# A change to a kernel

A Trainium2 kernel in raw Bass. Each change is traced through the code before it is run; then its result is given, and at the end why.

## The inputs

From the reference program:

~~~python
kernel_name = 'mk_decoder_postln_d1_seqx_r8_ad8b84'
~~~

The reference program's inputs, by name, type and shape:

~~~text
x: float32 [4, 256, 256]
itok_BxS_13_99985: int32 [4, 256]
ctx_2048: float32 [4, 256, 256]
L0_attn_q_a_w: float32 [192, 256]
L0_attn_q_a_ln_w: float32 [192]
L0_attn_q_b_w: float32 [3072, 192]
L0_attn_kv_a_w: float32 [128, 256]
L0_attn_kv_a_ln_w: float32 [64]
L0_attn_kv_b_w: float32 [4096, 64]
L0_attn_o_w: float32 [256, 2048]
L0_ffn_w_gate: float32 [16, 256]
L0_ffn_wg: float32 [16, 256, 176]
L0_ffn_wu: float32 [16, 256, 176]
L0_ffn_wd: float32 [16, 176, 256]
L0_ffn_sg: float32 [256, 352]
L0_ffn_su: float32 [256, 352]
L0_ffn_sd: float32 [352, 256]
~~~

## The kernel

This version passes the check below. Parts that the changes do not touch are left out, as marked.

~~~python
from contextlib import ExitStack
import concourse.bass as bass
from concourse import mybir
ALU = mybir.AluOpType
ACT = mybir.ActivationFunctionType
AX = mybir.AxisListType.X
F32 = mybir.dt.float32
F16 = mybir.dt.float16
BF16 = mybir.dt.bfloat16
I32 = mybir.dt.int32
U32 = mybir.dt.uint32
P = 128
BATCH, SEQ, D = 4, 256, 256
TOKENS = BATCH * SEQ
TILES = TOKENS // P
TPB = SEQ // P
DC = D // P
HEADS, NOPE, ROPE, VD = 16, 128, 64, 128
QHD = NOPE + ROPE
SCALE = float(QHD) ** -0.5
QR, KR = 192, 64
QC = QR // 2
HD = KR + ROPE
QG = 4
GROUPS = HEADS // QG
CTX = 4
CTX_STEP = 12500 // CTX
EXPERTS, TOPK, INNER = 16, 4, 176
HALF = INNER // 2
SHARED = 2
GU = 2 * INNER
RMS_EPS, LN_EPS = 1e-6, 1e-5
MASKED = -1e30
SLOT_TILES = (TOKENS * TOPK + EXPERTS * (P - 1)) // P
def decoder_layer(nc, xT, x, ids, wqkvT, qlnw, kvlnw, qnope, qpeT, kvb, woT, cosT, sinT, ctxT,
                  wgateT, wgu, wd, out):
    x2_dram = nc.dram_tensor("x2_dram", (TOKENS, D), F32, kind="Internal").ap()
    table = nc.dram_tensor("table", (EXPERTS * TOKENS, 1), U32, kind="Internal").ap()
    y_dram = nc.dram_tensor("y_dram", (SLOT_TILES * P, D), F32, kind="Internal").ap()
    with ExitStack() as ctx:
        def sb(name, shape, dt=F32):
            return ctx.enter_context(nc.sbuf_tensor(name, shape, dt))
        def sem(name):
            return ctx.enter_context(nc.semaphore(name))
        bank = [ctx.enter_context(nc.psum_tensor(f"bank{i}", [P, 512], F32)) for i in range(8)]
        ident = sb("ident", [P, P])
# ... lines 47 to 50 left out
        iota16 = sb("iota16", [P, EXPERTS])
        region = sb("region", [P, EXPERTS])
        before = sb("before", [P, EXPERTS, EXPERTS])
# ... lines 54 to 62 left out
        w_out = sb("w_out", [P, HEADS // 2, D])
        w_ctx = sb("w_ctx", [P, DC, CTX * D])
        w_gate = sb("w_gate", [P, DC, EXPERTS])
        w_gu = sb("w_gu", [P, DC, EXPERTS + SHARED, GU])
        area = sb("area", [P, (EXPERTS + SHARED) * 2 * D])
        w_down = area[0:HALF, :].rearrange("p (e c d) -> p e c d", e=EXPERTS + SHARED, c=2)
        raw_q = area[:, 0:HEADS * QR].rearrange("p (h r) -> p h r", h=HEADS)
        raw_kv = area[:, HEADS * QR:HEADS * (QR + 2 * KR)].rearrange("p (h t r) -> p h t r", h=HEADS, t=2)
# ... lines 71 to 85 stand in the diff
        k_t = sb("k_t", [P, SEQ])
        q_row_mem = sb("q_row_mem", [P, TPB * HEADS * HD])
        q_t_mem = sb("q_t_mem", [P, HEADS * SEQ])
        o_row_mem = sb("o_row_mem", [P, TPB * HEADS * KR])
        probs_mem = sb("probs_mem", [P, 3 * 3 * P])
        def carve(mem, parts):
            at, views = 0, []
            for width, pattern, sizes in parts:
                views.append(mem[:, at:at + width].rearrange(pattern, **sizes))
# ... lines 95 to 100 stand in the diff
        o_t, = carve(probs_mem, [(HEADS // 2 * P, "p (c t) -> p c t", dict(c=HEADS // 2))])
        pair = "p (r d) -> p r d", dict(r=2)
# ... lines 103 to 109 stand in the diff
            (SLOT_TILES * EXPERTS, "p (s e) -> p s e", dict(s=SLOT_TILES))])
        onehots, = carve(q_row_mem, [(TILES * TOPK * EXPERTS, "p (n e) -> p n e", dict(e=EXPERTS))])
        xs, e_xt, e_gate, e_act, e_act_t, ys, s_xt = carve(q_t_mem, [
            (XR * D, "p (r d) -> p r d", dict(r=XR)), (4 * P, "p (r c t) -> p r c t", dict(r=2, c=2)),
            (2 * INNER, *pair), (2 * INNER, *pair), (4 * P, "p (r c t) -> p r c t", dict(r=2, c=2)),
            (YR * D, "p (r d) -> p r d", dict(r=YR)), (DC * P, "p (c t) -> p c t", dict(c=DC))])
        e_act_t = e_act_t[0:HALF]
# ... lines 117 to 124 stand in the diff
        stats = sb("stats", [P, TPB, 6])
# ... lines 126 to 132 left out
        logits = sb("logits", [P, TILES, EXPERTS])
        top = sb("top", [P, TILES, 8])
        top_i = sb("top_i", [P, TILES, 8], U32)
        top_f = sb("top_f", [P, TILES, TOPK])
        onehot = sb("onehot", [P, 2, TOPK, EXPERTS])
# ... lines 138 to 140 left out
        placed = sb("placed", [P, 2, TOPK, EXPERTS])
        slot_f = sb("slot_f", [P, TILES, TOPK])
# ... lines 143 to 152 left out
        tile_expert = sb("tile_expert", [P, SLOT_TILES], I32)
        shift = sb("shift", [P, EXPERTS])
        y_slot = sb("y_slot", [P, TILES, TOPK], U32)
        tile_block = sb("tile_block", [P, SLOT_TILES], I32)
        shifted = sb("shifted", [P, TILES, EXPERTS])
        soft_sum = sb("soft_sum", [P, TILES])
        soft_inv = sb("soft_inv", [P, TILES])
# ... lines 160 to 166 stand in the diff
        in_rope = sem("in_rope")
# ... lines 168 to 208 left out
        phi_done = sem("phi_done")
        plo_done = sem("plo_done")
        pv_done = sem("pv_done")
        inv_done = sem("inv_done")
        onorm_done = sem("onorm_done")
        oturn_done = sem("oturn_done")
        ot_done = sem("ot_done")
        oproj_done = sem("oproj_done")
        r1_done = sem("r1_done")
        r1_stat = sem("r1_stat")
        r1_mom = sem("r1_mom")
        r1_eps = sem("r1_eps")
        r1_rstd = sem("r1_rstd")
# ... lines 222 to 233 left out
        r2_mom = sem("r2_mom")
        r2_eps = sem("r2_eps")
        r2_rstd = sem("r2_rstd")
# ... lines 237 to 242 left out
        route_step = sem("route_step")
        chosen_done = sem("chosen_done")
        seen_done = sem("seen_done")
# ... lines 246 to 251 stand in the diff
        s_xt_done = sem("s_xt_done")
# ... lines 253 to 258 left out
        s_sum_done = sem("s_sum_done")
# ... lines 260 to 281 left out
        r3_eps = sem("r3_eps")
# ... lines 283 to 316 stand in the diff
        def weave(long, short):
            long, short = list(long), list(short)
            done = 0
            for i, step in enumerate(long):
                yield step
                upto = (i + 1) * len(short) // len(long)
# ... lines 323 to 349 stand in the diff
                if name in steps:
                    steps[name](b, i)
        block = ctx.enter_context(nc.Block())
        @block.sync
        def _(sp):
            xt_v = xT.rearrange("(c p) t -> p c t", p=P)
            sp.dma_start(x_t[:, :, :], xt_v[:, :, 0:SEQ]).then_inc(in_xt, 16)
            sp.dma_start(w_qkv[:, :, :], wqkvT.rearrange("(c p) n -> p c n", p=P)).then_inc(in_wqkv, 16)
            sp.dma_start(w_qn[:, :], qlnw.partition_broadcast(P)).then_inc(in_norms, 16)
# ... lines 359 to 375 left out
            sp.dma_start(w_down, wd.rearrange("e (c p) d -> p e c d", p=HALF)).then_inc(in_wdown, 16)
            def next_x(b, h):
                if h == 0 and b + 1 < BATCH:
                    sp.wait_ge(qkv_done, TPB * (b + 1))
                    sp.dma_start(x_t[:, :, :], xt_v[:, :, (b + 1) * SEQ:(b + 2) * SEQ]).then_inc(in_xt, 16)
            def x2_store(b, j):
                n = TPB * b + j
                sp.wait_ge(x2_done, n + 1)
                sp.dma_start(x2_dram[n * P:(n + 1) * P, :], rows[:, n, :]).then_inc(x2_stored[n], 16)
# ... lines 385 to 409 stand in the diff
        def _(pool):
            pool.memset(zero_table[:, :], 0).then_inc(const_made, 1)
            pool.memset(ident[:, :], 0.0).then_inc(eye_made, 1)
# ... lines 413 to 416 left out
            pool.tensor_copy(ident16[:, :], ident[:, :]).then_inc(eye_made, 1)
# ... lines 418 to 468 left out
            def rstd_of(mom, eps, inverse, j, n):
                pool.wait_ge(mom, n + 1)
                pool.tensor_scalar(var_eps[:, j, :], moments[:, j, 1:2], LN_EPS, None, ALU.add)\
                    .then_inc(eps, 1)
                pool.wait_ge(eps, n + 1)
                pool.tensor_tensor(rstd[:, j, :], var_eps[:, j, :], minus_half[:, 0:1], ALU.pow)\
                    .then_inc(inverse, 1)
            def route(b, j):
                n = TPB * b + j
                pool.wait_ge(slot_done, n + 1)
                pool.wait_ge(table_zeroed, 16)
                for k in range(TOPK):
                    pool.indirect_dma_start(out=table, out_offset=bass.IndirectOffsetOnAxis(ap=slot[:, n, k:k + 1], axis=0),
                                            in_=token_id[:, n:n + 1], in_offset=None).then_inc(scattered, 16)
            def gather_x(s):
                if s >= SLOT_TILES:
                    return
# ... lines 486 to 502 stand in the diff
                    return
                if n == 0:
                    for r in range(YR):
                        pool.wait_ge(y_stored[r], 16 * len(range(r, SLOT_TILES, YR)))
                    pool.wait_ge(y_slot_done, 1)
                if TOPK * (n - 1) > 0:
                    pool.wait_ge(sum_step, TOPK * (n - 1))
                for k in range(TOPK):
                    pool.indirect_dma_start(out=back[:, n % 2, k, :], out_offset=None, in_=y_dram,
                                            in_offset=bass.IndirectOffsetOnAxis(ap=y_slot[:, n, k:k + 1], axis=0))\
                        .then_inc(back_in[n % 2], 16)
            def combine(b, n):
                if n == 0:
                    combine_gather(0)
# ... lines 517 to 525 stand in the diff
                n = TPB * b + j
# ... lines 527 to 532 left out
            def latents_t(b, j):
# ... lines 534 to 542 left out
            def absorb(b, i):
# ... lines 544 to 550 left out
            def q_absorbed(b, jg):
# ... lines 552 to 557 left out
            def q_turned(b, jg):
# ... lines 559 to 563 left out
                act.activation(q_t[:, QG * g:QG * g + QG, j * P:(j + 1) * P], bank[2 + g % 2][:, :].rearrange("p (h t) -> p h t", h=QG), ACT.Copy).then_inc(qt_done, 1)
            def exps(b, h):
                n = HEADS * b + h
                act.wait_ge(max_done, 2 * n + 2)
# ... lines 568 to 607 stand in the diff
                n = TPB * b + j
# ... lines 609 to 611 left out
                act.activation(s_xt[:, :, :], bank[4][:, 0:D].rearrange("p (c t) -> p c t", c=DC), ACT.Copy).then_inc(s_xt_done, 1)
# ... lines 613 to 617 left out
                for s in range(SHARED):
# ... lines 619 to 621 left out
                    act.activation(s_act_t[:, s], bank[4 + s][0:HALF, 0:2 * P].rearrange("p (c t) -> p c t", c=2), ACT.Copy).then_inc(s_actt_done, 1)
            def plan(b, i):
                act.wait_ge(soft_shift, 1)
# ... lines 625 to 647 stand in the diff
                n = TPB * b + j
# ... lines 649 to 653 left out
                for c in range(DC):
                    mm = pe.matmul(bank[j][:, 0:QR + HD], x_t[:, c, j * P:(j + 1) * P], w_qkv[:, c, :],
                                   start=(c == 0), stop=(c == DC - 1))
                mm.then_inc(qkv_done, 1)
            def latents_turn(b, j):
# ... lines 659 to 670 left out
            def absorb(b, i):
# ... lines 672 to 730 left out
            def turn(b, h):
# ... lines 732 to 738 left out
                for k in range(3):
                    mm = pe.transpose(bank[3 + h % 2][:, k * P:(k + 1) * P], probs[:, n % 3, k * P:(k + 1) * P],
                                      ident[:, :])
                mm.then_inc(pturn_done, 1)
            def values(b, h):
                n = HEADS * b + h
                pe.wait_ge(phi_done, n + 1)
                pe.wait_ge(plo_done, n + 1)
                pe.wait_ge(vlo_done, TPB * (b + 1))
                if h % 2 == 0:
                    if n // 2 - 1 > 0:
                        pe.wait_ge(onorm_done, n // 2 - 1)
                o = bank[5 + (h // 2) % 2]
                for q, blocks in enumerate(((0,), (1, 2))):
# ... lines 753 to 778 stand in the diff
                mm.then_inc(done, 1)
            def ctx_product(src_t, j, done):
                for half in range(2):
                    for c in range(DC):
# ... lines 783 to 793 stand in the diff
                pe.wait_ge(r1_done, TPB * (b + 1))
# ... lines 795 to 813 stand in the diff
                for c in range(DC):
# ... lines 815 to 820 stand in the diff
                at = D + EXPERTS
                pe.matmul(bank[4 + j][:, at:at + EXPERTS], earlier[:, :], chosen[:, n, :], start=True, stop=False)
                pe.matmul(bank[4 + j][:, at:at + EXPERTS], ones[:, :], seen[:, n, :], start=False, stop=True)\
                    .then_inc(rank_done, 1)
            def shared(b, j):
# ... lines 826 to 835 left out
                for c in range(DC):
                    mm = pe.transpose(bank[4][:, c * P:(c + 1) * P], rows[:, n, c * P:(c + 1) * P], ident[:, :])
# ... lines 838 to 841 left out
                for s in range(SHARED):
                    for c in range(DC):
                        mm = pe.matmul(bank[6 + s][:, 0:GU], s_xt[:, c, :], w_gu[:, c, EXPERTS + s, :],
                                       start=(c == 0), stop=(c == DC - 1))
                    mm.then_inc(s_gu_done, 1)
                for s in range(SHARED):
# ... lines 848 to 850 left out
                    for c in range(2):
                        mm = pe.transpose(bank[4 + s][0:HALF, c * P:(c + 1) * P], s_act[:, s, c * HALF:(c + 1) * HALF],
                                          ident[:, :])
                    mm.then_inc(s_turn_done, 1)
                pe.wait_ge(s_actt_done, 2 * n + 2)
                for k in range(2 * SHARED):
                    s, c = k // 2, k % 2
                    mm = pe.matmul(bank[6][:, 0:D], s_act_t[:, s, c, :], w_down[:, EXPERTS + s, c, :],
                                   start=(k == 0), stop=(k == 2 * SHARED - 1))
                mm.then_inc(s_down_done, 1)
            def plan(b, i):
                pe.wait_ge(seen_done, TILES)
# ... lines 863 to 907 stand in the diff
                dve.wait_ge(in_ids, 16)
# ... lines 909 to 921 left out
            def norm(b, j):
# ... lines 923 to 948 left out
            def q_rope(b, jg):
# ... lines 950 to 954 left out
                half = ROPE // 2
                q = bank[g % 2][:, :].rearrange("p (h d) -> p h d", h=QG)
                def table(t, a, w):
# ... lines 958 to 962 left out
            def maxima(b, h):
# ... lines 964 to 967 left out
                for q, (at, w) in enumerate(((0, P), (P, 2 * P))):
                    dve.tensor_reduce(neg_max[:, n % 3, q:q + 1], bank[h % 3][:, at:at + w], AX, ALU.max,
                                          negate=True).then_inc(max_done, 1)
# ... lines 971 to 979 stand in the diff
                    return
                n = HEADS * b + h
                pair = n // 2
                o = bank[5 + (h // 2) % 2][:, 0:4 * (KR + 1)].rearrange("p (h q r) -> p h q r", h=2, q=2)
                dve.wait_ge(pv_done, n + 1)
                if 2 * TPB * b > 0:
                    dve.wait_ge(oturn_done, 2 * TPB * b)
                if pair - 1 > 0:
                    dve.wait_ge(onorm_done, pair - 1)
# ... lines 989 to 992 left out
                dve.tensor_tensor(dst, o[:, :, :, 0:KR], inv, ALU.mult).then_inc(onorm_done, 1)
# ... lines 994 to 999 left out
                dve.tensor_scalar(dst, src, moments[:, j, 0:1], rstd[:, j, :], ALU.subtract, ALU.mult).then_inc(done, 1)
# ... lines 1001 to 1007 stand in the diff
            def x1_norm(b, j):
# ... lines 1009 to 1014 left out
            def up(b, j):
                n = TPB * b + j
                if n == 0:
                    dve.wait_ge(masks_step, 7)
                dve.wait_ge(up_done, n + 1)
                if n - 1 > 0:
                    dve.wait_ge(silu_done, n - 1)
                if n - 1 > 0:
                    dve.wait_ge(a_done, n - 1)
                dve.tensor_scalar(picked[:, j, :], expert_cols(0), picks[:, n, 0:1], None, ALU.mult).then_inc(pick_step, 1)
                for e in range(1, CTX):
                    if CTX * n + e > 0:
# ... lines 1027 to 1032 stand in the diff
                    dve.wait_ge(aturn_done, n - 1)
                dve.tensor_tensor(a_row[:, j, :], gated[:, j, :], picked[:, j, :], ALU.mult).then_inc(a_done, 1)
            def down(b, j):
                n = TPB * b + j
                dve.wait_ge(down_done, n + 1)
                dve.wait_ge(x1_done, n + 1)
                for e in range(CTX):
                    if CTX * n + e > 0:
                        dve.wait_ge(sel_step, CTX * n + e)
                    dve.scalar_tensor_tensor(out=res[:, j, :], in0=expert_cols(e), scalar=picks[:, n, e:e + 1],
                                                 in1=res[:, j, :],
                                                 op0=ALU.mult, op1=ALU.add).then_inc(sel_step, 1)
                dve.wait_ge(sel_step, CTX * (n + 1))
                stats_of(r2_stat, r2_mom, j, n, res[:, j, :])
# ... lines 1047 to 1072 stand in the diff
                dve.wait_ge(place_done, n + 1)
# ... lines 1074 to 1080 stand in the diff
                for s in range(SHARED):
# ... lines 1082 to 1084 left out
                    dve.tensor_tensor(s_act[:, s, :], bank[6 + s][:, INNER:GU], s_gate[:, s, :], ALU.mult).then_inc(s_act_done, 1)
                dve.wait_ge(s_down_done, n + 1)
                dve.wait_ge(x2_stored[n], 16)
                dve.tensor_tensor(rows[:, n, :], bank[6][:, 0:D], rows[:, n, :], ALU.add).then_inc(s_sum_done, 1)
            def plan(b, i):
                step = [0]
                def then(ins):
                    step[0] += 1
                    ins.then_inc(plan_step, 1)
                    dve.wait_ge(plan_step, step[0])
# ... lines 1095 to 1140 left out
                dve.tensor_reduce(soft_sum[:, :], shifted[:, :, :], AX, ALU.add).then_inc(soft_step, 1)
                dve.wait_ge(soft_step, 1)
                dve.reciprocal(soft_inv[:, :], soft_sum[:, :]).then_inc(soft_step, 1)
# ... lines 1144 to 1155 stand in the diff
                dve.tensor_copy(e_act_t[:, s % 2],
                                    bank[4 + s % 2][0:HALF, 0:2 * P].rearrange("p (c t) -> p c t", c=2)).then_inc(e_actt_done, 1)
            def combine(b, n):
# ... lines 1159 to 1161 left out
                dve.wait_ge(back_in[j], 16 * TOPK * (n // 2 + 1))
                dve.wait_ge(s_sum_done, n + 1)
                for k in range(TOPK):
                    if TOPK * n + k > 0:
                        dve.wait_ge(sum_step, TOPK * n + k)
                    dve.scalar_tensor_tensor(out=rows[:, n, :], in0=back[:, j, k, :], scalar=weight[:, n, k:k + 1],
                                                 in1=rows[:, n, :], op0=ALU.mult, op1=ALU.add).then_inc(sum_step, 1)
                dve.wait_ge(sum_step, TOPK * (n + 1))
                stats_of(r3_stat, r3_mom, j, n, rows[:, n, :])
                if n >= 2:
# ... lines 1172 to 1180 stand in the diff
    from concourse.bass_utils import run_bass_kernel_spmd
    a = {k: np.asarray(v) for k, v in inputs.items()}
    qb = a["L0_attn_q_b_w"].reshape(HEADS, QHD, QR)
    inv = np.float32(1.0) / np.float32(10000.0) ** (np.arange(0, ROPE, 2, dtype=np.float32) / np.float32(ROPE))
# ... lines 1185 to 1219 left out
~~~

## The check

Each version is built for the chip and then run in the instruction-level simulator with its race detector on. The run must end, and the outputs must be finite and agree with the reference within bounds. A version can fail by a data race, a semaphore race, a deadlock, NaN or inf, wrong values, a read of memory that it has not written, or a refusal by the build. The simulator fills memory that was never written with NaN and refuses most reads of bytes that still belong to an earlier tile. The race detector takes semaphore waits and drains, with what follows from them, as order. Queue order serves between TensorE's matmuls and transposes, except in the row-tile case below; on another engine it does not order a compute instruction's write after an earlier compute instruction's read, whatever the distance. It also counts as data races, when nothing orders them, two engines on one PSUM bank and 32-partition quadrant, reads included; two matmuls from different row tiles of one tiling mode into one bank and quadrant; and two Pool instructions in which different Q7 cores both read or both write the same 16 partitions, the cores being counted from each operand's start partition. A wait on an engine's compute instruction covers its earlier compute instructions. Most reads of SBUF or PSUM bytes last written under another tensor's name are refused, padding included.

## Change 1, to the kernel above

~~~diff
--- before.py
+++ after.py
@@ -71,15 +71,12 @@
         raw_o = area[:, HEADS * (QR + 2 * KR):HEADS * (QR + 2 * KR + D)].rearrange("p (h d) -> p h d", h=HEADS)
         x_t = sb("x_t", [P, DC, SEQ])
         rows = sb("rows", [P, TILES, D])
-        act_junk = sb("act_junk", [P, TPB, QR + KR])
         ssq = sb("ssq", [P, 2 * TPB])
         ssq_eps = sb("ssq_eps", [P, 2 * TPB])
         minus_half = sb("minus_half", [P, 2 * TPB])
         rms = sb("rms", [P, 2 * TPB])
         qn = sb("qn", [P, TPB, QR])
         kv_row = sb("kv_row", [P, TPB, HD])
-        k_cos = sb("k_cos", [P, TPB, ROPE])
-        k_sin = sb("k_sin", [P, TPB, ROPE])
         v_hi = sb("v_hi", [P, TPB, KR + 2], F16)
         v_lo = sb("v_lo", [P, TPB, KR + 2], F16)
         qn_t = sb("qn_t", [QC, 2, SEQ])
@@ -95,6 +92,9 @@
                 at += width
             return views
         q_row, = carve(q_row_mem, [(TPB * HEADS * HD, "p (j h d) -> p j h d", dict(j=TPB, h=HEADS))])
+        act_junk, k_cos, k_sin = carve(q_row_mem, [
+            (TPB * (QR + KR), "p (j r) -> p j r", dict(j=TPB)), (TPB * ROPE, "p (j r) -> p j r", dict(j=TPB)),
+            (TPB * ROPE, "p (j r) -> p j r", dict(j=TPB))])
         q_t, = carve(q_t_mem, [(HEADS * SEQ, "p (h t) -> p h t", dict(h=HEADS))])
         o_row, = carve(o_row_mem, [(TPB * HEADS * KR, "p (j o) -> p j o", dict(j=TPB))])
         probs, = carve(probs_mem, [(9 * P, "p (r k) -> p r k", dict(r=3))])
@@ -103,7 +103,7 @@
         picked, gated, a_row, s_act_t = carve(o_row_mem, [(2 * D, *pair)] * 3 + [
             (4 * P, "p (s c t) -> p s c t", dict(s=2, c=2))])
         s_act_t = s_act_t[0:HALF]
-        XR, YR = 4, 3
+        XR, YR, IR = 5, 3, 8
         back, fin, s_gate, s_act, begun = carve(q_row_mem, [
             (2 * TOPK * D, "p (r k d) -> p r k d", dict(r=2, k=TOPK)), (2 * D, *pair),
             (2 * INNER, *pair), (2 * INNER, *pair),
@@ -117,8 +117,8 @@
         q_cos = sb("q_cos", [P, 2, QG, ROPE])
         q_sin = sb("q_sin", [P, 2, QG, ROPE])
         neg_max = sb("neg_max", [P, 3, TPB])
-        p_hi = sb("p_hi", [P, 2, 3 * P], F16)
-        p_lo = sb("p_lo", [P, 2, 3 * P], F16)
+        p_hi = sb("p_hi", [P, 3, 3 * P], F16)
+        p_lo = sb("p_lo", [P, 3, 3 * P], F16)
         inv_sum = sb("inv_sum", [P, 2, 2 * TPB])
         res = sb("res", [P, TPB, D])
         turned = sb("turned", [P, TPB, DC, P])
@@ -160,7 +160,7 @@
         soft_top = sb("soft_top", [P, TILES, TOPK])
         weight = sb("weight", [P, TILES, TOPK])
         zero_table = full[:, :, :].rearrange("p e n -> p (e n)").bitcast(U32)
-        idx = sb("idx", [P, XR, 1], U32)
+        idx = sb("idx", [P, IR, 1], U32)
         in_xt = sem("in_xt")
         in_wqkv = sem("in_wqkv")
         in_norms = sem("in_norms")
@@ -246,6 +246,7 @@
         rank_done = sem("rank_done")
         place_done = sem("place_done")
         placed_done = sem("placed_done")
+        slotf_done = sem("slotf_done")
         slot_done = sem("slot_done")
         scattered = sem("scattered")
         s_xturn_done = sem("s_xturn_done")
@@ -283,34 +284,39 @@
         r3_rstd = sem("r3_rstd")
         fin_done = sem("fin_done")
         x2_stored = [sem(f"x2_stored{n}") for n in range(TILES)]
-        idx_in = [sem(f"idx_in{r}") for r in range(XR)]
+        idx_in = [sem(f"idx_in{r}") for r in range(IR)]
         xs_in = [sem(f"xs_in{r}") for r in range(XR)]
         y_stored = [sem(f"y_stored{r}") for r in range(YR)]
         back_in = [sem(f"back_in{r}") for r in range(2)]
         fin_stored = [sem(f"fin_stored{r}") for r in range(2)]
-        def core_order(b):
-            for h in range(HEADS + 3):
-                if h < HEADS:
-                    yield "scores", b, h
-                if 2 <= h < HEADS + 2:
-                    yield "turn", b, h - 2
-                if h >= 3:
-                    yield "values", b, h - 3
-        def front_order(b):
-            yield "qkv", b, 0
-            yield "qkv", b, 1
-            yield "norm", b, 0
-            yield "norm", b, 1
-            for j in range(TPB):
-                for g in range(GROUPS + 1):
-                    if g < GROUPS:
-                        yield "qproj", b, (j, g)
-                    if g >= 1:
-                        yield "qturn", b, (j, g - 1)
-        def back_order(b):
-            for step in ("oproj", "x1", "up", "down", "x2", "route"):
-                for j in range(TPB):
-                    yield step, b, j
+        def core_order(b, tail=()):
+            for h in range(HEADS + 6):
+                for behind, step in enumerate(("scores", "exp", None, "turn", "low", "values", "out")):
+                    if step and 0 <= h - behind < HEADS:
+                        yield step, b, h - behind
+                yield from (step for at, step in tail if at == h)
+        def front_tail(b):
+            return [(HEADS + 1, ("qkv", b, 0)), (HEADS + 1, ("qkv", b, 1)),
+                    (HEADS + 4, ("norm", b, 0)), (HEADS + 4, ("norm", b, 1))]
+        def qproj_order(b):
+            groups = [(j, g) for j in range(TPB) for g in range(GROUPS)]
+            return [("qproj", b, jg) for jg in groups], [("qturn", b, jg) for jg in groups]
+        def back_and_front(b):
+            q, t = qproj_order(b + 1)
+            yield from (("oturn", b, (0, 0)), ("oturn", b, (0, 1)), ("fturn", b + 1, 0), ("oproj", b, 0),
+                        ("oturn", b, (1, 0)), ("oturn", b, (1, 1)), ("fturn", b + 1, 1), q[0], ("oproj", b, 1),
+                        ("x1", b, 0), q[1], ("x1turn", b, 0), ("x1", b, 1), t[0], ("up", b, 0), ("x1turn", b, 1),
+                        q[2], ("act", b, 0), t[1], ("up", b, 1), q[3], ("aturn", b, 0), ("act", b, 1), t[2],
+                        ("down", b, 0), ("aturn", b, 1), q[4], t[3], ("down", b, 1), q[5], ("x2", b, 0), t[4],
+                        ("x2turn", b, 0), ("x2", b, 1), q[6], ("gate", b, 0), ("x2turn", b, 1), t[5],
+                        ("gate", b, 1), q[7], ("rank", b, 0), t[6], ("rank", b, 1), t[7])
+        def back_alone(b):
+            yield from (("oturn", b, (0, 0)), ("oturn", b, (0, 1)), ("oproj", b, 0),
+                        ("oturn", b, (1, 0)), ("oturn", b, (1, 1)), ("oproj", b, 1),
+                        ("x1", b, 0), ("x1turn", b, 0), ("up", b, 0), ("x1", b, 1), ("x1turn", b, 1),
+                        ("act", b, 0), ("up", b, 1), ("aturn", b, 0), ("act", b, 1), ("down", b, 0),
+                        ("aturn", b, 1), ("down", b, 1), ("x2", b, 0), ("x2turn", b, 0), ("gate", b, 0),
+                        ("x2", b, 1), ("x2turn", b, 1), ("gate", b, 1), ("rank", b, 0), ("rank", b, 1))
         def shared_order(b):
             for j in range(TPB):
                 yield "shared", b, j
@@ -323,27 +329,30 @@
                 yield from short[done:upto]
                 done = upto
         def order():
-            front = list(front_order(0))
-            yield from front[:4]
+            yield from ((step, 0, j) for step in ("qkv", "norm", "fturn") for j in range(TPB))
             yield "absorb", 0, 0
-            yield from front[4:]
+            q, t = qproj_order(0)
+            yield from (step for i in range(len(q) + 2) for step in q[i:i + 1] + t[i - 2:i - 1] if i >= 2 or step in q)
             for b in range(BATCH):
-                yield from core_order(b)
                 if b + 1 < BATCH:
-                    yield from weave(front_order(b + 1), back_order(b))
+                    yield from core_order(b, front_tail(b + 1))
+                    yield from back_and_front(b)
                 else:
-                    yield from back_order(b)
+                    yield from core_order(b)
+                    yield from back_alone(b)
             yield "plan", 0, 0
             for b in range(SHARED_EARLY):
                 yield from shared_order(b)
-            yield from ((("e_x", 0, s) if k == 0 else ("e_y", 0, s - 1))
-                        for s in range(SLOT_TILES + 1) for k in range(2)
-                        if (k == 0 and s < SLOT_TILES) or (k == 1 and s >= 1))
+            for s in range(SLOT_TILES + 3):
+                for behind, stage in enumerate(("e_turn", "e_gate_up", "e_act_turn", "e_down")):
+                    if 0 <= s - behind < SLOT_TILES:
+                        yield stage, 0, s - behind
             late = [step for b in range(SHARED_EARLY, BATCH) for step in shared_order(b)]
             yield from weave([("combine", 0, n) for n in range(len(late))], late)
             for n in range(len(late), TILES):
                 yield "combine", 0, n
         SHARED_EARLY = 2
+        IDX_AHEAD, X_AHEAD = 7, 4
         ORDER = list(order())
         def run(steps):
             for name, b, i in ORDER:
@@ -385,25 +394,26 @@
             def plan(b, i):
                 sp.wait_ge(plan_done, 2)
                 sp.wait_ge(scattered, 16 * TILES * TOPK)
-                idx_load(0)
-                idx_load(1)
-                idx_load(2)
+                for s in range(IDX_AHEAD):
+                    idx_load(s)
             def idx_load(s):
                 if s >= SLOT_TILES:
                     return
-                if s >= XR:
-                    sp.wait_ge(xs_in[s % XR], 16 * (s // XR))
+                if s >= IR:
+                    used = s - IR
+                    sp.wait_ge(xs_in[used % XR], 16 * (used // XR + 1))
                 block_no = sp.value_load(tile_block[0:1, s:s + 1], min_val=0, max_val=EXPERTS * TILES - 1)
-                sp.dma_start(idx[:, s % XR, :], table[bass.ds(block_no * P, P), :]).then_inc(idx_in[s % XR], 16)
-            def e_x(b, s):
-                idx_load(s + 3)
-            def e_y(b, s):
+                sp.dma_start(idx[:, s % IR, :], table[bass.ds(block_no * P, P), :]).then_inc(idx_in[s % IR], 16)
+            def e_turn(b, s):
+                idx_load(s + IDX_AHEAD)
+            def e_down(b, s):
                 sp.wait_ge(e_y_done, s + 1)
                 sp.dma_start(y_dram[s * P:(s + 1) * P, :], ys[:, s % YR, :]).then_inc(y_stored[s % YR], 16)
             def combine(b, n):
                 sp.wait_ge(fin_done, n + 1)
                 sp.dma_start(out[n * P:(n + 1) * P, :], fin[:, n % 2, :]).then_inc(fin_stored[n % 2], 16)
-            run({"scores": next_x, "x2": x2_store, "plan": plan, "e_x": e_x, "e_y": e_y, "combine": combine})
+            run({"scores": next_x, "x2": x2_store, "plan": plan, "e_turn": e_turn, "e_down": e_down,
+                 "combine": combine})
             for r in range(2):
                 sp.wait_ge(fin_stored[r], 16 * TILES // 2)
         @block.gpsimd
@@ -486,17 +496,17 @@
                 if s == 0:
                     for n in range(TILES):
                         pool.wait_ge(x2_stored[n], 16)
-                pool.wait_ge(idx_in[s % XR], 16 * (s // XR + 1))
+                pool.wait_ge(idx_in[s % IR], 16 * (s // IR + 1))
                 if s >= XR:
                     pool.wait_ge(e_turn_done, s - XR + 1)
                 pool.indirect_dma_start(out=xs[:, s % XR, :], out_offset=None, in_=x2_dram,
-                                        in_offset=bass.IndirectOffsetOnAxis(ap=idx[:, s % XR, :], axis=0))\
+                                        in_offset=bass.IndirectOffsetOnAxis(ap=idx[:, s % IR, :], axis=0))\
                     .then_inc(xs_in[s % XR], 16)
             def plan(b, i):
-                gather_x(0)
-                gather_x(1)
-            def e_x(b, s):
-                gather_x(s + 2)
+                for s in range(X_AHEAD):
+                    gather_x(s)
+            def e_turn(b, s):
+                gather_x(s + X_AHEAD)
             gathered = [0]
             def combine_gather(n):
                 if n >= TILES:
@@ -517,9 +527,9 @@
                 combine_gather(n + 1)
                 rstd_of(r3_mom, r3_eps, r3_rstd, n % 2, n)
             run({"norm": rms_of, "qproj": q_rotary,
-                 "x1": lambda b, j: rstd_of(r1_mom, r1_eps, r1_rstd, j, TPB * b + j),
-                 "x2": lambda b, j: rstd_of(r2_mom, r2_eps, r2_rstd, j, TPB * b + j),
-                 "route": route, "plan": plan, "e_x": e_x, "combine": combine})
+                 "oproj": lambda b, j: rstd_of(r1_mom, r1_eps, r1_rstd, j, TPB * b + j),
+                 "down": lambda b, j: rstd_of(r2_mom, r2_eps, r2_rstd, j, TPB * b + j),
+                 "rank": route, "plan": plan, "e_turn": e_turn, "combine": combine})
         @block.scalar
         def _(act):
             def mean_squares(b, j):
@@ -568,40 +578,42 @@
                 if n - 2 > 0:
                     act.wait_ge(pturn_done, n - 2)
                 if TPB * b > 0:
-                    act.wait_ge(oproj_done, TPB * b)
+                    act.wait_ge(oproj_done, 2 * TPB * b)
                 for q, (at, w) in enumerate(((0, P), (P, 2 * P))):
                     act.activation(probs[:, n % 3, at:at + w], bank[h % 3][:, at:at + w], ACT.Exp,
                                    bias=neg_max[:, n % 3, q:q + 1]).then_inc(exp_done, 1)
             def probs_hi(b, h):
                 n = HEADS * b + h
                 act.wait_ge(pturn_done, n + 1)
-                if n - 1 > 0:
-                    act.wait_ge(pv_done, n - 1)
-                act.activation(p_hi[:, n % 2, :], bank[3 + h % 2][:, 0:3 * P], ACT.Copy).then_inc(phi_done, 1)
-            def o_turned(b, j):
-                n = TPB * b + j
-                for half in range(2):
-                    act.wait_ge(oturn_done, 2 * n + half + 1)
-                    if n > 0:
-                        act.wait_ge(oproj_done, n)
-                    act.activation(o_t[:, 4 * half:4 * half + 4, :], bank[4 + half][:, :].rearrange("p (c t) -> p c t", c=4), ACT.Copy).then_inc(ot_done, 1)
+                if n - 2 > 0:
+                    act.wait_ge(pv_done, n - 2)
+                act.activation(p_hi[:, n % 3, :], bank[3 + h % 2][:, 0:3 * P], ACT.Copy).then_inc(phi_done, 1)
+            def o_turned(b, jh):
+                j, half = jh
+                n = TPB * b + j
+                act.wait_ge(oturn_done, 2 * n + half + 1)
+                if n > 0:
+                    act.wait_ge(oproj_done, 2 * (n - 1) + half + 1)
+                act.activation(o_t[:, 4 * half:4 * half + 4, :], bank[4 + half][:, :].rearrange("p (c t) -> p c t", c=4), ACT.Copy).then_inc(ot_done, 1)
             def turned_back(j, n, turn_done, used, done, used_n):
                 act.wait_ge(turn_done, n + 1)
                 if used_n > 0:
                     act.wait_ge(used, used_n)
                 act.activation(turned[:, j], bank[4 + j][:, 0:D].rearrange("p (c t) -> p c t", c=DC), ACT.Copy)\
                     .then_inc(done, 1)
-            def up(b, j):
+            def x1_turned(b, j):
                 n = TPB * b + j
                 turned_back(j, n, x1turn_done, gate_done, x1t_done, n - 1)
+            def gate_act(b, j):
+                n = TPB * b + j
                 act.wait_ge(pick_step, CTX * (n + 1))
                 if n - 1 > 0:
                     act.wait_ge(a_done, n - 1)
                 act.activation(gated[:, j, :], picked[:, j, :], ACT.Silu).then_inc(silu_done, 1)
-            def down(b, j):
+            def a_turned(b, j):
                 n = TPB * b + j
                 turned_back(j, n, aturn_done, up_done, at_done, n + 1)
-            def route(b, j):
+            def x2_turned(b, j):
                 n = TPB * b + j
                 turned_back(j, n, x2turn_done, down_done, x2t_done, n + 1)
             def shared(b, j):
@@ -625,23 +637,25 @@
                 act.activation(shifted[:, :, :], shifted[:, :, :], ACT.Exp).then_inc(soft_exp, 1)
                 act.wait_ge(soft_shift, 2)
                 act.activation(soft_top[:, :, :], soft_top[:, :, :], ACT.Exp).then_inc(soft_exp, 1)
-            def e_x(b, s):
+            def e_turn(b, s):
                 act.wait_ge(e_turn_done, s + 1)
                 if s - 1 > 0:
                     act.wait_ge(e_gu_done, s - 1)
                 act.activation(e_xt[:, s % 2], bank[s % 2][:, 0:D].rearrange("p (c t) -> p c t", c=DC), ACT.Copy).then_inc(e_xt_done, 1)
+            def e_gate_up(b, s):
                 act.wait_ge(e_gu_done, s + 1)
                 if s - 1 > 0:
                     act.wait_ge(e_act_done, s - 1)
                 act.activation(e_gate[:, s % 2, :], bank[2 + s % 2][:, 0:INNER], ACT.Silu).then_inc(e_silu_done, 1)
-            def e_y(b, s):
+            def e_down(b, s):
                 act.wait_ge(e_down_done, s + 1)
                 if s >= YR:
                     act.wait_ge(y_stored[s % YR], 16 * (s // YR))
                 act.activation(ys[:, s % YR, :], bank[6 + s % 2][:, 0:D], ACT.Copy).then_inc(e_y_done, 1)
-            run({"qkv": mean_squares, "norm": latents_t, "absorb": absorb, "qproj": q_absorbed, "qturn": q_turned,
-                 "scores": exps, "turn": probs_hi, "oproj": o_turned, "up": up, "down": down, "route": route,
-                 "shared": shared, "plan": plan, "e_x": e_x, "e_y": e_y})
+            run({"qkv": mean_squares, "fturn": latents_t, "absorb": absorb, "qproj": q_absorbed, "qturn": q_turned,
+                 "exp": exps, "turn": probs_hi, "oturn": o_turned, "x1turn": x1_turned, "act": gate_act,
+                 "aturn": a_turned, "x2turn": x2_turned,
+                 "shared": shared, "plan": plan, "e_turn": e_turn, "e_gate_up": e_gate_up, "e_down": e_down})
         @block.tensor
         def _(pe):
             def qkv(b, j):
@@ -753,26 +767,29 @@
                     at = (2 * (h % 2) + q) * (KR + 1)
                     parts = [(pp, vv, k) for k in blocks for pp, vv in ((p_hi, v_hi), (p_hi, v_lo), (p_lo, v_hi))]
                     for i, (pp, vv, k) in enumerate(parts):
-                        mm = pe.matmul(o[:, at:at + KR + 1], pp[:, n % 2, k * P:(k + 1) * P],
+                        mm = pe.matmul(o[:, at:at + KR + 1], pp[:, n % 3, k * P:(k + 1) * P],
                                        vv[:, k // 2, 0:KR + 1], start=(i == 0), stop=(i == len(parts) - 1))
                 mm.then_inc(pv_done, 1)
+            def oturn(b, jh):
+                j, half = jh
+                n = TPB * b + j
+                pe.wait_ge(onorm_done, HEADS // 2 * (b + 1))
+                if 2 * n + half - 1 > 0:
+                    pe.wait_ge(ot_done, 2 * n + half - 1)
+                for k in range(4):
+                    at = (4 * half + k) * P
+                    mm = pe.transpose(bank[4 + half][:, k * P:(k + 1) * P], o_row[:, j, at:at + P], ident[:, :])
+                mm.then_inc(oturn_done, 1)
             def oproj(b, j):
                 n = TPB * b + j
-                pe.wait_ge(onorm_done, HEADS // 2 * (b + 1))
-                for half in range(2):
-                    if 2 * n + half - 1 > 0:
-                        pe.wait_ge(ot_done, 2 * n + half - 1)
-                    for k in range(4):
-                        at = (4 * half + k) * P
-                        mm = pe.transpose(bank[4 + half][:, k * P:(k + 1) * P], o_row[:, j, at:at + P], ident[:, :])
-                    mm.then_inc(oturn_done, 1)
                 if n == 0:
                     pe.wait_ge(absorbed_o_kept, 4)
-                pe.wait_ge(ot_done, 2 * n + 2)
-                for c in range(HEADS // 2):
-                    mm = pe.matmul(bank[6 + j][:, 0:D], o_t[:, c, :], w_out[:, c, :],
-                                   start=(c == 0), stop=(c == HEADS // 2 - 1))
-                mm.then_inc(oproj_done, 1)
+                for half in range(2):
+                    pe.wait_ge(ot_done, 2 * n + half + 1)
+                    for c in range(4 * half, 4 * half + 4):
+                        mm = pe.matmul(bank[6 + j][:, 0:D], o_t[:, c, :], w_out[:, c, :],
+                                       start=(c == 0), stop=(c == HEADS // 2 - 1))
+                    mm.then_inc(oproj_done, 1)
             def turn2(src, j, done):
                 for c in range(DC):
                     mm = pe.transpose(bank[4 + j][:, c * P:(c + 1) * P], src[:, c * P:(c + 1) * P], ident[:, :])
@@ -783,11 +800,13 @@
                         mm = pe.matmul(bank[6 + half][:, :], src_t[:, j, c, :], w_ctx[:, c, half * 512:(half + 1) * 512],
                                        start=(c == 0), stop=(c == DC - 1))
                 mm.then_inc(done, 1)
-            def up(b, j):
+            def x1turn(b, j):
                 n = TPB * b + j
                 pe.wait_ge(x1_done, n + 1)
                 pe.wait_ge(ot_done, 2 * TPB * (b + 1))
                 turn2(res[:, j, :], j, x1turn_done)
+            def up(b, j):
+                n = TPB * b + j
                 pe.wait_ge(x1t_done, n + 1)
                 if n == 0:
                     pe.wait_ge(in_wctx, 16)
@@ -795,19 +814,23 @@
                 if CTX * n > 0:
                     pe.wait_ge(pick_step, CTX * n)
                 ctx_product(turned, j, up_done)
-            def down(b, j):
+            def aturn(b, j):
                 n = TPB * b + j
                 pe.wait_ge(a_done, n + 1)
                 turn2(a_row[:, j, :], j, aturn_done)
+            def down(b, j):
+                n = TPB * b + j
                 pe.wait_ge(at_done, n + 1)
                 pe.wait_ge(pick_step, CTX * TPB * (b + 1))
                 if CTX * n > 0:
                     pe.wait_ge(sel_step, CTX * n)
                 ctx_product(turned, j, down_done)
-            def route(b, j):
+            def x2turn(b, j):
                 n = TPB * b + j
                 pe.wait_ge(x2_done, n + 1)
                 turn2(rows[:, n, :], j, x2turn_done)
+            def gate(b, j):
+                n = TPB * b + j
                 pe.wait_ge(x2t_done, n + 1)
                 if n == 0:
                     pe.wait_ge(in_wgate, 16)
@@ -815,6 +838,8 @@
                     mm = pe.matmul(bank[4 + j][:, D:D + EXPERTS], turned[:, j, c, :], w_gate[:, c, :],
                                    start=(c == 0), stop=(c == DC - 1))
                 mm.then_inc(gate_done, 1)
+            def rank(b, j):
+                n = TPB * b + j
                 pe.wait_ge(chosen_done, n + 1)
                 if n > 0:
                     pe.wait_ge(seen_done, n)
@@ -863,45 +888,50 @@
                 pe.wait_ge(place_done, TILES)
                 pe.matmul(bank[7][:, 0:EXPERTS], ones[:, :], seen[:, TILES, :], start=True, stop=True)\
                     .then_inc(count_done, 1)
-            def e_x(b, s):
+            def e_turn(b, s):
                 pe.wait_ge(xs_in[s % XR], 16 * (s // XR + 1))
                 if s - 1 > 0:
                     pe.wait_ge(e_xt_done, s - 1)
                 for c in range(DC):
                     mm = pe.transpose(bank[s % 2][:, c * P:(c + 1) * P], xs[:, s % XR, c * P:(c + 1) * P], ident[:, :])
                 mm.then_inc(e_turn_done, 1)
+            expert_of = {}
+            def e_gate_up(b, s):
                 if s == 0:
                     pe.wait_ge(plan_done, 2)
-                e = pe.value_load(tile_expert[0:1, s:s + 1], min_val=0, max_val=EXPERTS - 1)
+                expert_of[s] = pe.value_load(tile_expert[0:1, s:s + 1], min_val=0, max_val=EXPERTS - 1)
                 pe.wait_ge(e_xt_done, s + 1)
                 if s - 1 > 0:
                     pe.wait_ge(e_act_done, s - 1)
                 for c in range(DC):
-                    mm = pe.matmul(bank[2 + s % 2][:, 0:GU], e_xt[:, s % 2, c, :], w_gu[:, c, bass.ds(e, 1), :],
+                    mm = pe.matmul(bank[2 + s % 2][:, 0:GU], e_xt[:, s % 2, c, :], w_gu[:, c, bass.ds(expert_of[s], 1), :],
                                    start=(c == 0), stop=(c == DC - 1))
                 mm.then_inc(e_gu_done, 1)
-            def e_y(b, s):
+            def e_act_turn(b, s):
                 pe.wait_ge(e_act_done, s + 1)
                 if s < 2:
                     pe.wait_ge(s_actt_done, 2 * TPB * SHARED_EARLY)
-                    pe.wait_ge(s_sum_done, TPB * SHARED_EARLY)
                 if s - 1 > 0:
                     pe.wait_ge(e_actt_done, s - 1)
                 for c in range(2):
                     mm = pe.transpose(bank[4 + s % 2][0:HALF, c * P:(c + 1) * P], e_act[:, s % 2, c * HALF:(c + 1) * HALF],
                                       ident[:, :])
                 mm.then_inc(e_aturn_done, 1)
-                e = pe.value_load(tile_expert[0:1, s:s + 1], min_val=0, max_val=EXPERTS - 1)
+            def e_down(b, s):
                 pe.wait_ge(e_actt_done, s + 1)
+                if s < 2:
+                    pe.wait_ge(s_sum_done, TPB * SHARED_EARLY)
                 if s - 1 > 0:
                     pe.wait_ge(e_y_done, s - 1)
                 for c in range(2):
-                    mm = pe.matmul(bank[6 + s % 2][:, 0:D], e_act_t[:, s % 2, c, :], w_down[:, bass.ds(e, 1), c, :],
+                    mm = pe.matmul(bank[6 + s % 2][:, 0:D], e_act_t[:, s % 2, c, :], w_down[:, bass.ds(expert_of[s], 1), c, :],
                                    start=(c == 0), stop=(c == 1))
                 mm.then_inc(e_down_done, 1)
-            run({"qkv": qkv, "norm": latents_turn, "absorb": absorb, "qproj": qproj, "qturn": qturn, "scores": scores,
-                 "turn": turn, "values": values, "oproj": oproj, "up": up, "down": down, "route": route,
-                 "shared": shared, "plan": plan, "e_x": e_x, "e_y": e_y})
+            run({"qkv": qkv, "fturn": latents_turn, "absorb": absorb, "qproj": qproj, "qturn": qturn, "scores": scores,
+                 "turn": turn, "values": values, "oturn": oturn, "oproj": oproj, "x1turn": x1turn, "up": up,
+                 "aturn": aturn, "down": down, "x2turn": x2turn, "gate": gate, "rank": rank,
+                 "shared": shared, "plan": plan, "e_turn": e_turn, "e_gate_up": e_gate_up, "e_act_turn": e_act_turn,
+                 "e_down": e_down})
         @block.vector
         def _(dve):
             def masks():
@@ -971,9 +1001,9 @@
             def probs_lo(b, h):
                 n = HEADS * b + h
                 dve.wait_ge(phi_done, n + 1)
-                if n - 1 > 0:
-                    dve.wait_ge(pv_done, n - 1)
-                dve.tensor_tensor(p_lo[:, n % 2, :], bank[3 + h % 2][:, 0:3 * P], p_hi[:, n % 2, :],
+                if n - 2 > 0:
+                    dve.wait_ge(pv_done, n - 2)
+                dve.tensor_tensor(p_lo[:, n % 3, :], bank[3 + h % 2][:, 0:3 * P], p_hi[:, n % 3, :],
                                       ALU.subtract).then_inc(plo_done, 1)
             def head_out(b, h):
                 if h % 2 == 0:
@@ -1001,7 +1031,7 @@
             def oproj(b, j):
                 n = TPB * b + j
                 dve.wait_ge(in_x, 16)
-                dve.wait_ge(oproj_done, n + 1)
+                dve.wait_ge(oproj_done, 2 * n + 2)
                 dve.tensor_tensor(res[:, j, :], bank[6 + j][:, 0:D], rows[:, n, :], ALU.add).then_inc(r1_done, 1)
                 dve.wait_ge(r1_done, n + 1)
                 stats_of(r1_stat, r1_mom, j, n, res[:, j, :])
@@ -1027,6 +1057,8 @@
                         dve.wait_ge(pick_step, CTX * n + e)
                     dve.scalar_tensor_tensor(out=picked[:, j, :], in0=expert_cols(e), scalar=picks[:, n, e:e + 1],
                                                  in1=picked[:, j, :], op0=ALU.mult, op1=ALU.add).then_inc(pick_step, 1)
+            def act_product(b, j):
+                n = TPB * b + j
                 dve.wait_ge(silu_done, n + 1)
                 dve.wait_ge(pick_step, CTX * (n + 1))
                 if n - 1 > 0:
@@ -1047,26 +1079,28 @@
             def x2_norm(b, j):
                 n = TPB * b + j
                 normed(r2_rstd, j, n, rows[:, n, :], res[:, j, :], x2_done)
-            def route(b, j):
-                n = TPB * b + j
-                step = [5 * n]
-                def then(ins):
-                    step[0] += 1
-                    ins.then_inc(route_step, 1)
-                    dve.wait_ge(route_step, step[0])
+            def gate(b, j):
+                n = TPB * b + j
                 dve.wait_ge(gate_done, n + 1)
                 dve.tensor_copy(logits[:, n, :], bank[4 + j][:, D:D + EXPERTS]).then_inc(logits_done, 1)
                 dve.wait_ge(logits_done, n + 1)
-                then(dve.max(top[:, n, :], logits[:, n, :]))
-                then(dve.max_index(top_i[:, n, :], top[:, n, :], logits[:, n, :]))
-                then(dve.tensor_copy(top_f[:, n, :], top_i[:, n, 0:TOPK]))
+                dve.max(top[:, n, :], logits[:, n, :]).then_inc(route_step, 1)
+                dve.wait_ge(route_step, 4 * n + 1)
+                dve.max_index(top_i[:, n, :], top[:, n, :], logits[:, n, :]).then_inc(route_step, 1)
+                dve.wait_ge(route_step, 4 * n + 2)
+                dve.tensor_copy(top_f[:, n, :], top_i[:, n, 0:TOPK]).then_inc(route_step, 1)
+                dve.wait_ge(route_step, 4 * n + 3)
                 dve.wait_ge(eye_made, 18)
-                then(dve.tensor_tensor(onehot[:, j], iota16[:, :].unsqueeze(1).broadcast_to([P, TOPK, EXPERTS]),
-                                       top_f[:, n, :].unsqueeze(2).broadcast_to([P, TOPK, EXPERTS]), ALU.is_equal))
+                dve.tensor_tensor(onehot[:, j], iota16[:, :].unsqueeze(1).broadcast_to([P, TOPK, EXPERTS]),
+                                  top_f[:, n, :].unsqueeze(2).broadcast_to([P, TOPK, EXPERTS]), ALU.is_equal)\
+                    .then_inc(route_step, 1)
+                dve.wait_ge(route_step, 4 * n + 4)
                 with nc.allow_low_precision(reason="sums of at most 8 ones are exact"):
                     dve.tensor_reduce(chosen[:, n, :], onehot[:, j].rearrange("p k e -> p e k"), AX, ALU.add).then_inc(chosen_done, 1)
                     dve.wait_ge(chosen_done, n + 1)
                     dve.tensor_tensor(seen[:, n + 1, :], seen[:, n, :], chosen[:, n, :], ALU.add).then_inc(seen_done, 1)
+            def rank(b, j):
+                n = TPB * b + j
                 dve.wait_ge(rank_done, n + 1)
                 at = D + EXPERTS
                 dve.tensor_tensor(place[:, n, :], bank[4 + j][:, at:at + EXPERTS], region[:, :], ALU.add).then_inc(place_done, 1)
@@ -1074,7 +1108,8 @@
                 dve.tensor_tensor(placed[:, j], onehot[:, j],
                                       place[:, n, :].unsqueeze(1).broadcast_to([P, TOPK, EXPERTS]), ALU.mult).then_inc(placed_done, 1)
                 dve.wait_ge(placed_done, n + 1)
-                then(dve.tensor_reduce(slot_f[:, n, :], placed[:, j], AX, ALU.add))
+                dve.tensor_reduce(slot_f[:, n, :], placed[:, j], AX, ALU.add).then_inc(slotf_done, 1)
+                dve.wait_ge(slotf_done, n + 1)
                 dve.tensor_copy(slot[:, n, :], slot_f[:, n, :]).then_inc(slot_done, 1)
             def shared(b, j):
                 n = TPB * b + j
@@ -1144,12 +1179,12 @@
                 dve.wait_ge(soft_step, 2)
                 dve.tensor_tensor(weight[:, :, :], soft_top[:, :, :],
                                       soft_inv[:, :].unsqueeze(2).broadcast_to([P, TILES, TOPK]), ALU.mult).then_inc(weight_done, 1)
-            def e_x(b, s):
+            def e_gate_up(b, s):
                 dve.wait_ge(e_silu_done, s + 1)
                 if s - 1 > 0:
                     dve.wait_ge(e_aturn_done, s - 1)
                 dve.tensor_tensor(e_act[:, s % 2, :], bank[2 + s % 2][:, INNER:GU], e_gate[:, s % 2, :], ALU.mult).then_inc(e_act_done, 1)
-            def e_y(b, s):
+            def e_act_turn(b, s):
                 dve.wait_ge(e_aturn_done, s + 1)
                 if s - 1 > 0:
                     dve.wait_ge(e_down_done, s - 1)
@@ -1172,9 +1207,11 @@
                     dve.wait_ge(fin_stored[j], 16 * (n // 2))
                 normed(r3_rstd, j, n, fin[:, j, :], rows[:, n, :], fin_done)
             masks()
-            run({"norm": norm, "qproj": q_rope, "scores": maxima, "turn": probs_lo, "values": head_out,
-                 "oproj": oproj, "x1": x1_norm, "up": up, "down": down, "x2": x2_norm, "route": route,
-                 "shared": shared, "plan": plan, "e_x": e_x, "e_y": e_y, "combine": combine})
+            run({"norm": norm, "qproj": q_rope, "scores": maxima, "low": probs_lo, "out": head_out,
+                 "oproj": oproj, "x1": x1_norm, "up": up, "act": act_product, "down": down, "x2": x2_norm,
+                 "gate": gate, "rank": rank,
+                 "shared": shared, "plan": plan, "e_gate_up": e_gate_up, "e_act_turn": e_act_turn,
+                 "combine": combine})
 def kernel(**inputs):
     import numpy as np
     import concourse.bacc as bacc
~~~

### Trace

1. Hunks in order.
   - `act_junk`, `k_cos`, `k_sin` become views of `q_row_mem`.
   - `XR` goes 4 to 5, and new `IR` = 8 sizes `idx`.
   - `p_hi`/`p_lo` get 3 slots.
   - New semaphore `slotf_done`; longer `idx_in` and `xs_in`.
   - The order generators are rewritten: core lags, `front_tail`, `back_and_front`, `back_alone`, a four-stage expert pipeline.
   - SP and Pool: prefetch distances 7 and 4; `rstd_of` moves to the "oproj" and "down" steps.
   - ACT: `exps` wait, `probs_hi` ring, `o_turned` by half, split turns, split expert steps.
   - PE: `oturn` split off; `oproj_done` counts two per tile; up/down/route split; `expert_of` kept between stages.
   - DVE: `probs_lo` ring, `act_product`, `gate`/`rank`, `route_step` four per tile.

2. Space. Removed per partition: 2048 + 512 + 512 = 3072 bytes. Added: 2·384·2 = 1536 for `p_hi`/`p_lo`, and 16 for `idx`. SBUF shrinks. Carve of `q_t_mem`: 1280 + 512 + 352 + 352 + 512 + 768 + 256 = 4032, within 16·256 = 4096. The `q_row_mem` views end at 512 + 128 + 128 = 768 of 4096. Six semaphores are added; the full count cannot be formed.

3. Can `act_junk` overwrite a live `q_row`? `front_tail` puts qkv(b+1) at h = 17. The sums read bank j, so they follow `qkv_done`. PE issued it after every qturn(b), the readers of `q_row`, and a wait on PE covers its earlier instructions. In the other direction, `q_row`(b+1) is first written at q[0], after fturn(b+1,1). That turn needs `kv_row`, which is made from `k_cos`/`k_sin`, and `qn`, which is made from the sums. The norm bodies are left out, but the dataflow orders the junk write and the rope reads before the qproj product. All views belong to the one tensor `q_row_mem`, so no name changes.

4. Core lags are scores 0, exp 1, turn 3, low 4, values 5, out 6. For n = 5, `probs_hi` writes slot 2, last used by values(2), and waits `pv_done` >= 3. That is correct for a ring of 3. values(2) stands at step 7 and turn(5) at step 8, so there is no cycle. `exps`(n) waits `pturn_done` >= n-2; turn(n-3) is at step n and exp(n) at n+1. values(14) waits `onorm_done` >= 8b+6, given by out(11) at step 17; values(14) is at step 19. All close.

5. Banks 3 and 4 stay a ring of two. turn(h) now stands before values(h-2) on PE, where it once stood after it. The order against low(h-2) must come from a wait in `turn`, whose lines before the transposes are left out. low(h-2) is at step h+2 and turn(h) at h+3, so such a wait can be met. Its presence is not printed.

6. The same kind of question for the tail. qkv(b+1,0) writes bank 0, last read by exp(15) at step 16. The preceding turn(14) covers only exp(14) and older, so qkv needs its own exp wait; those lines are left out. norm(b+1) at step 20 may rewrite `v_hi`/`v_lo` while values(15), also step 20, reads them, and out(15) comes only at 21. The norm lines are left out. The placement right after exp(15) and values(15) lets explicit waits be met without a cycle. No printed line shows a fault.

7. `oproj_done` gives counts 1 and 2 for tile 0. `o_turned`(n=1, half 0) waits 2·0+0+1 = 1, after chunks 0..3 of tile 0 were read; half 1 waits 2. DVE waits 2n+2, so both halves have accumulated. `exps`(b=1) waits 4, which covers both tiles of `o_t` in `probs_mem`. Only c == 0 has `start`, and no other matmul enters between the halves. `oturn`(n=1, half 0) waits `ot_done` >= 1, which frees bank 4. The first `oturn` waits `onorm_done` 8(b+1), which implies the last `plo` and `head_out` reads of banks 4 to 6 are over.

8. Back phase on banks 4 to 7.
   - x1turn waits `ot_done` 4(b+1).
   - up0 waits `r1_done` 2(b+1) before banks 6 and 7.
   - up1 waits `pick_step` 4n; down0 waits 8(b+1); down1 waits `sel_step` 4n.
   - aturn0 on bank 4 follows up0, which waited `x1t_done`; aturn1 on bank 5 follows up1.
   - x2turn follows down's `at_done`. gate waits `x2t_done`. rank waits `chosen_done`, after the logits were copied.
   - `turned`: x1_turned(n=2) waits `gate_done` 1, a_turned waits `up_done` n+1, x2_turned waits `down_done` n+1.

   Front work in between uses banks 0 and 1 for qproj and 2 and 3 for qturn. The bank of `latents_turn` is not printed.

9. Deadlock in the woven list? Each engine follows one ORDER. q[i] always precedes t[i], oproj precedes x1, x1 its turn, up its act, aturn its down, gate its rank. Pool's rstd at "oproj" waits `r1_mom`, made by DVE in that same step, whose `oproj_done` wait comes from PE. For batch 0, i = 0 gives `t[-2:-1]` = [t6], filtered out by `step in q`; i = 1 gives an empty slice; i = 9 gives t7. All eight turns appear once.

10. Routing. For n = 0 `route_step` reaches 4, and the waits are 4n+1 to 4n+4. gate(1) uses `onehot[:, 1]` before rank(0) reads `onehot[:, 0]`. `slotf_done` orders `slot_f` before `slot`, and `slot_done` releases the scatter. A left-out waiter on the old total of 5 per tile cannot be ruled out; the printed ones agree.

11. Index and x rings. Index loads 0..6 fill at plan; idx_load(7) uses slot 7. idx_load(8) waits `xs_in[0]` >= 16 (gather 0). Middle case s = 23: used = 15, `xs_in[0]` >= 64, the fourth gather of slot 0. Last s = 46: used = 38, `xs_in[3]` >= 128, the eighth of slot 3. gather(5) waits `e_turn_done` >= 1, and PE's e_turn had waited gather 0, so increments of one `xs_in` do not overlap. `idx_in` is likewise serialised by the gather's completion. The Trainium skill's DMA page wants one semaphore per in-flight slot, and that holds here.

12. Expert pipeline, middle s = 20.
    - ACT e_turn waits `e_gu_done` 19 (gate_up 18, iteration 19).
    - DVE e_act waits `e_aturn_done` 19 (iteration 20).
    - DVE e_act_t waits `e_down_done` 19 (down 18, iteration 21) while itself at 22.
    - PE down waits `e_y_done` 19, freeing bank 6.

    s = 0 and 1: banks 4 and 5 wait `s_actt_done` 8, banks 6 and 7 wait `s_sum_done` 4 at e_down. Shared sums read bank 6 only, so moving that wait is sound. s = 46 ends at iteration 49, the last of `SLOT_TILES + 3` = 50.

13. `expert_of[s]` is loaded at iteration s+1 and used at s+3, with two further loads between. Each `value_load` gives its own value, and register allocation belongs to the layer above the assembler. Roughly three live values is small, and one load per s replaces two.

14. Weighing. Printed counts, rings and orders agree. The remaining risk is in left-out waits: `turn` on banks 3 and 4, `qkv` on bank 0, `norm` on `v_hi`. The riskiest visible access is `act_junk` over `q_row_mem`, closed by `qkv_done` behind the qturns. The forecast is a pass, with a data race as the main alternative.

Verdict before the run: it passes the check (chance of passing: 75 in 100).

### Result

The version passed the check.

## Why change 1 passed

A near version deadlocked:

~~~text
DeadlockException: Deadlock detected!
simulate(): machine quiescent with 7 timeline(s) still parked — deadlock:
  Core 0: DVE waits for an instruction of its own.
  Core 0: DVE is stuck at I-8268 (MaxIndex, kernel.py:1088): route_step (Sem179) is 5 and must be >= 6. DVE I-8268 (MaxIndex, kernel.py:1088) would add 1, but DVE is stuck at it; 34 more instructions would add to it.
  Core 0: SP is stuck at I-81 (DMACopy, kernel.py:392): x2_done (Sem173) is 2 and must be >= 3. DVE I-8588 (TensorScalarPtr, kernel.py:1029) would add 1, but comes 200 instructions after I-8268, where DVE is stuck; 5 more instructions would add to it.
[cut]
~~~

From that version to this one:

~~~diff
--- before.py
+++ after.py
@@ -247,4 +247,5 @@
         place_done = sem("place_done")
         placed_done = sem("placed_done")
+        slotf_done = sem("slotf_done")
         slot_done = sem("slot_done")
         scattered = sem("scattered")
@@ -1085,14 +1086,14 @@
                 dve.wait_ge(logits_done, n + 1)
                 dve.max(top[:, n, :], logits[:, n, :]).then_inc(route_step, 1)
-                dve.wait_ge(route_step, 5 * n + 1)
+                dve.wait_ge(route_step, 4 * n + 1)
                 dve.max_index(top_i[:, n, :], top[:, n, :], logits[:, n, :]).then_inc(route_step, 1)
-                dve.wait_ge(route_step, 5 * n + 2)
+                dve.wait_ge(route_step, 4 * n + 2)
                 dve.tensor_copy(top_f[:, n, :], top_i[:, n, 0:TOPK]).then_inc(route_step, 1)
-                dve.wait_ge(route_step, 5 * n + 3)
+                dve.wait_ge(route_step, 4 * n + 3)
                 dve.wait_ge(eye_made, 18)
                 dve.tensor_tensor(onehot[:, j], iota16[:, :].unsqueeze(1).broadcast_to([P, TOPK, EXPERTS]),
                                   top_f[:, n, :].unsqueeze(2).broadcast_to([P, TOPK, EXPERTS]), ALU.is_equal)\
                     .then_inc(route_step, 1)
-                dve.wait_ge(route_step, 5 * n + 4)
+                dve.wait_ge(route_step, 4 * n + 4)
                 with nc.allow_low_precision(reason="sums of at most 8 ones are exact"):
                     dve.tensor_reduce(chosen[:, n, :], onehot[:, j].rearrange("p k e -> p e k"), AX, ALU.add).then_inc(chosen_done, 1)
@@ -1108,6 +1109,6 @@
                                       place[:, n, :].unsqueeze(1).broadcast_to([P, TOPK, EXPERTS]), ALU.mult).then_inc(placed_done, 1)
                 dve.wait_ge(placed_done, n + 1)
-                dve.tensor_reduce(slot_f[:, n, :], placed[:, j], AX, ALU.add).then_inc(route_step, 1)
-                dve.wait_ge(route_step, 5 * n + 5)
+                dve.tensor_reduce(slot_f[:, n, :], placed[:, j], AX, ALU.add).then_inc(slotf_done, 1)
+                dve.wait_ge(slotf_done, n + 1)
                 dve.tensor_copy(slot[:, n, :], slot_f[:, n, :]).then_inc(slot_done, 1)
             def shared(b, j):
~~~

The place most easily broken is `route_step` after `route` was split. Both orders now issue gate(b,0), gate(b,1), rank(b,0), rank(b,1), so everything in gate(1) precedes rank(0) on the in-order DVE queue. The near version counted five increments per tile, the fifth coming from the `slot_f` reduce in `rank`. gate(0) gives 4 and the `dve.max` of gate(1) makes 5, but the next wait was `5 * n + 1` = 6. The missing increment sat in rank(0), behind that wait. The message shows exactly this: DVE at MaxIndex, `route_step` 5, needing 6. With 40 increments over 8 tiles, 5 done and 1 at the stuck instruction, the 34 others match. SP's wait for `x2_done` 3 is a consequence.

Here the reduce increments `slotf_done` and waits `n + 1`, and gate alone drives `route_step`: tile 1 reaches 5 and waits `4 * n + 1` = 5. The old `route` kept all five increments of a tile together through `then` and `step = [5 * n]`, so 5n was correct there. The deciding rule, from code and message: a count that only the waiting engine raises must be reachable from increments earlier in that engine's actual issue order. The other printed ring counts also agree with the new order. Waits inside `turn`, `qkv` and `norm` are left out; the clean run covers them in the simulator only.

The trace in hindsight. The forecast was right. Step 10 comes nearest: it has gate(1) before rank(0), four increments per tile and the separate `slotf_done`. It ran only n = 0 and did not say that a count of five would block tile 1 at 5 against 6, so the sharpest risk was closed without being named; step 14 ranked `act_junk` first instead. Steps 5 and 6 rested on left-out waits in `turn`, `qkv` and `norm`, step 3 partly on left-out norm bodies, step 10 on possible left-out waiters, and step 13 on a guess about live registers. The result settles these for the checker, not for a chip (not run).

To carry over. When a stage is split and its halves are interleaved over tiles, recount each semaphore shared by the halves along the new issue order, starting with tile 1. A wait that counts the full per-tile total of all earlier tiles, such as `5 * n + 1`, is valid only if all of those tiles' increments precede it.
